# A change to a kernel

A Trainium2 kernel in raw Bass. Each change is traced through the code before it is run; then its result is given, and at the end why.

## The inputs

From the reference program:

~~~python
kernel_name = 'mk_macaron_d1_jaxref_r4_f051a0'
_drawn_inputs = setup_inputs
def setup_inputs(seed: int=0):
    np.random.seed(seed)
    _w = jnp.asarray
    def _L0_attn_setup():
        import jax, jax.numpy as jnp
        import numpy as np
        B, T, D = (2, 512, 512)
        QH, KVH = (16, 4)
        HD = D // QH
        def rotate_half(x):
            d = x.shape[-1] // 2
            return jnp.concatenate([-x[..., d:], x[..., :d]], axis=-1)
        def rope_tables(head_dim, seq_len, theta=10000.0):
            freqs = 1.0 / theta ** (jnp.arange(0, head_dim, 2, dtype=jnp.float32) / head_dim)
            t = jnp.arange(seq_len, dtype=jnp.float32)
            ang = t[:, None] * freqs[None, :]
            cos = jnp.tile(jnp.cos(ang), (1, 2))
            sin = jnp.tile(jnp.sin(ang), (1, 2))
            return (cos, sin)
        def apply_rope(x, cos, sin):
            c = cos[None, None, :, :]
            s = sin[None, None, :, :]
            return x * c + rotate_half(x) * s
        key = jax.random.key(seed)
        kx, kq, kk, kv, ko = jax.random.split(key, 5)
        scale = D ** (-0.5)
        return {'x': jax.random.normal(kx, (B, T, D), dtype=jnp.float32), 'wq': jax.random.normal(kq, (D, D), dtype=jnp.float32) * scale, 'wk': jax.random.normal(kk, (D, KVH * HD), dtype=jnp.float32) * scale, 'wv': jax.random.normal(kv, (D, KVH * HD), dtype=jnp.float32) * scale, 'wo': jax.random.normal(ko, (D, D), dtype=jnp.float32) * scale}
    _L0_attn_in = _L0_attn_setup()
    def _L0_ffn_setup():
        import jax, jax.numpy as jnp
        import numpy as np
        N_EXPERTS = 8
        TOP_K = 2
        D_MODEL = 512
        D_FF = 256
        BATCH, SEQ = (2, 512)
        def _trunc_normal(key, shape, fan_in):
            std = jnp.sqrt(1.0 / 3.0) / jnp.sqrt(float(fan_in))
            return jax.random.truncated_normal(key, -2.0, 2.0, shape, dtype=jnp.float32) * std
        key = jax.random.key(seed)
        kx, kr, k1, k2, k3 = jax.random.split(key, 5)
        x = jax.random.normal(kx, (BATCH, SEQ, D_MODEL), dtype=jnp.float32)
        router_w = jax.random.uniform(kr, (N_EXPERTS, D_MODEL), dtype=jnp.float32, minval=-1.0, maxval=1.0) / jnp.sqrt(float(D_MODEL))
        w1 = _trunc_normal(k1, (N_EXPERTS, D_MODEL, D_FF), D_MODEL)
        w2 = _trunc_normal(k2, (N_EXPERTS, D_MODEL, D_FF), D_MODEL)
        w3 = _trunc_normal(k3, (N_EXPERTS, D_FF, D_MODEL), D_FF)
        return {'x': x, 'router_w': router_w, 'w1': w1, 'w2': w2, 'w3': w3}
    _L0_ffn_in = _L0_ffn_setup()
    _d = {'L0_attn_x': _L0_attn_in['x'], 'L0_attn_wq': _L0_attn_in['wq'], 'L0_attn_wk': _L0_attn_in['wk'], 'L0_attn_wv': _L0_attn_in['wv'], 'L0_attn_wo': _L0_attn_in['wo'], 'L0_ffn_router_w': _L0_ffn_in['router_w'], 'L0_ffn_w1': _L0_ffn_in['w1'], 'L0_ffn_w2': _L0_ffn_in['w2'], 'L0_ffn_w3': _L0_ffn_in['w3']}
    _x0 = _d['L0_attn_x']
    _d['L0_attn_x'] = jax.random.normal(jax.random.fold_in(jax.random.key(seed), 1), (1, 2048, 512), dtype=_x0.dtype)
    del _x0
    return _d
def setup_inputs(seed=0):
    import zlib
    import numpy as np
    out = dict(_drawn_inputs(seed))
    spreads = {}
    factors = {}
    for name, (base, spread) in spreads.items():
        noise = np.random.default_rng([zlib.crc32(name.encode()), seed]).standard_normal(out[name].shape)
        drawn = base * np.exp(spread * noise) if base else spread * noise
        out[name] = jnp.asarray(drawn.astype(out[name].dtype))
    for name, factor in factors.items():
        out[name] = (out[name] * factor).astype(out[name].dtype)
    return out
~~~

## The kernel

This version passes the check below. Parts that the changes do not touch are left out, as marked.

~~~python
from contextlib import ExitStack
import concourse.bass as bass
from concourse import mybir
P = 128
T = 2048
D = 512
NT = T // P
NE = 8
FF = 256
NJ = 39
NS = NJ * P
RW = 516
QH = 16
HD = 32
KVH = 4
NB = 4
BQ = 512
F32 = mybir.dt.float32
F32R = mybir.dt.float32r
BF16 = mybir.dt.bfloat16
I32 = mybir.dt.int32
U32 = mybir.dt.uint32
ALU = mybir.AluOpType
ACT = mybir.ActivationFunctionType
AX = mybir.AxisListType
C_ID = 0
C_PAD = 128
C_IOTA = 130
C_TRI8 = C_IOTA + P
C_THR = C_TRI8 + 64
C_IOTAJ = C_THR + 16
C_TOK = C_IOTAJ + NJ * NE
C_SEL = C_TOK + 2 * NT
C_HOT = C_SEL + 512
C_ZERO = C_HOT + 40
CW = C_ZERO + 512
CB_U = 0
CB_ONE = 128
CB_MASK = 256
CBW = 768
KB1 = 1024
BASE = 16640
# ... lines 43 to 46 left out
A_K = Q0 + 128 * KB1
A_V = A_K + 32 * KB1
A_T = A_V + 8 * KB1
E_SMALL = A_V + 2752
E_BIG = E_SMALL + 8000
KEEP = 222912
NG = 4
class Queue:
    def __init__(self, nc, ctx, eng, name):
        self.e = eng
        self.s = ctx.enter_context(nc.semaphore(f"s_{name}"))
        self.n = 0
        self.seen = {}
    def need(self, *marks):
        for m in marks:
            if m is not None and self.seen.get(m[0].name, 0) < m[1]:
                self.e.wait_ge(m[0], m[1])
                self.seen[m[0].name] = m[1]
    def mark(self, ins):
        self.n += 1
        ins.then_inc(self.s, 1)
        return (self.s, self.n)
class Landing:
    def __init__(self, nc, ctx, name):
        self.s = ctx.enter_context(nc.semaphore(f"d_{name}"))
        self.n = 0
    def mark(self, ins):
        self.n += 16
        ins.then_inc(self.s, 16)
        return (self.s, self.n)
class Prog:
    pass
def setup(nc, ctx):
    g = Prog()
    g.nc = nc
    g.ctx = ctx
    g.pe = Queue(nc, ctx, nc.tensor, "pe")
    g.act = Queue(nc, ctx, nc.scalar, "act")
    g.dve = Queue(nc, ctx, nc.vector, "dve")
    g.pool = Queue(nc, ctx, nc.gpsimd, "pool")
    g.sp = Queue(nc, ctx, nc.sync, "sp")
    g.bank = [ctx.enter_context(nc.psum_tensor(f"bank{i}", [P, 2, 512], F32)) for i in range(4)]
    g.land = {}
    return g
def land(g, name):
    if name not in g.land:
        g.land[name] = Landing(g.nc, g.ctx, name)
    return g.land[name]
def bk(g, i):
    return g.bank[i // 2][:, i % 2, :]
class Area:
    def __init__(self, g, at, end):
        self.g, self.at, self.end = g, at, end
    def __call__(self, name, shape, dt=F32):
        n = 2 if dt == BF16 else 4
        for d in shape[1:]:
            n *= d
        t = self.g.nc.alloc_sbuf_tensor_at(name, shape, dt, offset=self.at)
        self.at += -(-n // 32) * 32
        assert self.at <= self.end, (name, self.at, self.end)
        return t
class Banks:
    def __init__(self, ids):
        self.ids, self.free, self.n = ids, [None] * len(ids), 0
    def take(self):
        self.n = (self.n + 1) % len(self.ids)
        return self.n, self.ids[self.n], self.free[self.n]
def rstd_of(g, var_eps, sd, y, t, ready):
    dve, act, nc = g.dve, g.act, g.nc
    act.need(ready)
    m = act.mark(nc.scalar.activation(sd, var_eps, ACT.Sqrt))
    dve.need(m)
    m = dve.mark(nc.vector.reciprocal(y, sd))
    dve.need(m)
    m = dve.mark(nc.vector.tensor_tensor(t, y, y, ALU.mult))
    dve.need(m)
    m = dve.mark(nc.vector.tensor_tensor(t, t, var_eps, ALU.mult))
    dve.need(m)
    m = dve.mark(nc.vector.tensor_scalar(t, t, -0.5, 1.5, ALU.mult, ALU.add))
    dve.need(m)
    return dve.mark(nc.vector.tensor_tensor(y, y, t, ALU.mult))
class Router:
    def __init__(self, g, f, area, small, xnd, RT, nx):
# ... lines 130 to 132 left out
        self.st = small(f"st{f}", [P, 4, 6])
        self.mv = small(f"mv{f}", [P, 4, 2])
        self.sm = small(f"sm{f}", [P, 4, 4])
        self.M8 = small(f"M8{f}", [P, NT, 8])
        self.I8 = small(f"I8{f}", [P, NT, 8], U32)
        self.m_xn = [None] * NT
        self.m_store = [None] * 4
        self.m_tr = [None] * NT
# ... lines 141 to 144 left out
    def norm(self, q, x4, ready, c0=0, c1=4):
        for c in range(c0, c1):
            self.stats(x4, ready[min(c - c0, len(ready) - 1):][:1], c)
        self.solve(q, c0, c1)
        for c in range(c0, c1):
            self.scale(q, x4, c)
    def stats(self, x4, ready, c):
        dve = self.g.dve
        dve.need(*ready)
        self.m_st = dve.mark(self.g.nc.vector.bn_stats(self.st[:, c, :], x4[:, c, :]))
    def solve(self, q, c0, c1):
        g, nc, dve = self.g, self.g.nc, self.g.dve
        st, mv, sm = self.st, self.mv, self.sm
        dve.need(self.m_st)
        for c in range(c0, c1):
            m = dve.mark(nc.vector.bn_aggr(mv[:, c, :], st[:, c, :]))
        dve.need(m)
        m = dve.mark(nc.vector.tensor_scalar(sm[:, 0, c0:c1], mv[:, c0:c1, 1], 1e-5, None, ALU.add))
        m = rstd_of(g, sm[:, 0, c0:c1], sm[:, 1, c0:c1], sm[:, 2, c0:c1], sm[:, 3, c0:c1], m)
        old = q - self.nx
        dve.need(m, self.m_store[old] if old >= 0 else None, self.m_tr[4 * old + 3] if old >= 0 else None)
    def scale(self, q, x4, c):
        g, nc, dve = self.g, self.g.nc, self.g.dve
        o = 4 * q % (4 * self.nx)
        self.m_xn[4 * q + c] = dve.mark(nc.vector.tensor_scalar(
            self.XN[:, o + c, :], x4[:, c, :], self.mv[:, c, 0:1], self.sm[:, 2, c:c + 1], ALU.subtract, ALU.mult))
        if c == 3:
            g.sp.need(self.m_xn[4 * q + 3])
            self.m_store[q] = land(g, f"xn{self.f}_{q % self.nx}").mark(nc.sync.dma_start(
                self.xnd[512 * q:512 * q + 512, :].rearrange("(i p) d -> p i d", p=P), self.XN[:, o:o + 4, :]))
    def turn(self, i, banks):
        g, nc, pe, act = self.g, self.g.nc, self.g.pe, self.g.act
        n, w, free = banks.take()
        pe.need(self.m_xn[i], free, g.m_const)
        for k in range(4):
            ins = nc.tensor.transpose(bk(g, w)[:, k * P:k * P + P], self.XN[:, i % (4 * self.nx), k * P:k * P + P],
                                      g.K[:, C_ID:C_ID + P])
        self.m_tr[i] = pe.mark(ins)
        act.need(self.m_tr[i], self.m_lt[i // 4 - 1] if i >= 4 else None)
        self.m_xT[i] = banks.free[n] = act.mark(nc.scalar.copy(self.xT[:, i % 4, :], bk(g, w)))
    def logits(self, q, banks):
        g, nc, pe, dve = self.g, self.g.nc, self.g.pe, self.g.dve
        n, w, free = banks.take()
# ... lines 188 to 195 left out
        banks.free[n] = dve.mark(nc.vector.tensor_copy(self.xT[:, 0, 0:P], bk(g, w)[:, 0:P]))
# ... lines 197 to 199 left out
        n, w, free = banks.take()
# ... lines 201 to 209 left out
        banks.free[n] = self.m_ix[4 * q + 3]
def route(g, f, R, after, K, m_k, then, then2):
    nc, pe, act, dve, sp = g.nc, g.pe, g.act, g.dve, g.sp
    big = Area(g, E_BIG, KEEP)
    LL = big(f"LL{f}", [P, 2 * NT, P])
    HV = big(f"HV{f}", [P, 2 * NT, 3, NJ])
    small = Area(g, E_SMALL, E_BIG)
    IF = small(f"IF{f}", [P, 2, NT])
    OH = small(f"OH{f}", [P, 2, NT, NE])
    A = small(f"A{f}", [P, NT, NE], BF16)
# ... lines 220 to 224 left out
    SL = small(f"SL{f}", [P, NT, NE])
    SF = small(f"SF{f}", [P, 2 * NT])
    SI = small(f"SI{f}", [P, 2 * NT], I32)
    HI = small(f"HI{f}", [P, 2, 2 * NT], I32)
    HF = small(f"HF{f}", [P, 2, 2 * NT])
    cj = small(f"cj{f}", [P, NJ, NE])
    EF = small(f"EF{f}", [P, NJ])
    EI = small(f"EI{f}", [P, NJ], I32)
    wd = small(f"wd{f}", [P, 4, NT])
    WV = small(f"WV{f}", [P, 2, NT])
    TF = small(f"TF{f}", [P, NJ])
    TD = small(f"TD{f}", [P, NJ])
    TK = small(f"TK{f}", [P, NJ], U32)
    DI = small(f"DI{f}", [P, NJ], U32)
    DW = small(f"DW{f}", [P, NJ])
    M8, I8 = R.M8, R.I8
    dve.need(R.m_ix[NT - 1], *after)
    m_d = dve.mark(nc.vector.tensor_tensor(wd[:, 0, :], M8[:, :, 1], M8[:, :, 0], ALU.subtract))
    act.need(m_d)
    m_e = act.mark(nc.scalar.activation(wd[:, 1, :], wd[:, 0, :], ACT.Exp))
# ... lines 245 to 249 left out
    dve.need(m)
    m_A = dve.mark(nc.vector.tensor_tensor(A[:], OH[:, 0, :, :], OH[:, 1, :, :], ALU.add))
    then(m_A)
    pe.need(m_A, *after)
    one = g.KB[:, CB_ONE:CB_ONE + P]
# ... lines 255 to 268 left out
    dve.need(m)
    m = dve.mark(nc.vector.tensor_reduce(tl[:], cm[:], AX.X, ALU.add))
    dve.need(m)
    m = dve.mark(nc.vector.tensor_tensor(
        c8[:], K[:, C_TRI8:C_TRI8 + 64].rearrange("p (a b) -> p a b", b=NE),
        tl[:].unsqueeze(1).to_broadcast([P, NE, NE]), ALU.mult))
    dve.need(m)
    m_ba = dve.mark(nc.vector.tensor_reduce(ba[:], c8[:], AX.X, ALU.add))
    dve.need(m_ba, m_rk)
    m = dve.mark(nc.vector.scalar_tensor_tensor(
        out=SL[:], in0=ba[:].unsqueeze(1).to_broadcast([P, NT, NE]), scalar=128.0,
        in1=bk(g, 0)[:, 0:P].rearrange("p (i e) -> p i e", e=NE), op0=ALU.mult, op1=ALU.add))
    dve.need(m)
    for k in range(2):
        m = dve.mark(nc.vector.tensor_tensor(OH[:, k], SL[:], OH[:, k], ALU.mult))
    dve.need(m)
    m = dve.mark(nc.vector.tensor_reduce(SF[:].rearrange("p (k i) -> p k i", k=2), OH[:], AX.X, ALU.add))
    dve.need(m)
    m = dve.mark(nc.vector.tensor_copy(SI[:], SF[:]))
# ... lines 288 to 292 left out
    dve.need(m_e)
    m = dve.mark(nc.vector.tensor_scalar(wd[:, 2, :], wd[:, 1, :], 1.0, None, ALU.add))
    dve.need(m)
    m = dve.mark(nc.vector.reciprocal(wd[:, 3, :], wd[:, 2, :]))
    dve.need(m)
    m = dve.mark(nc.vector.tensor_tensor(wd[:, 0, :], wd[:, 1, :], wd[:, 3, :], ALU.mult))
    nc.vector.tensor_scalar(WV[:, 0, :], wd[:, 3, :], 0.5, None, ALU.mult)
    dve.need(m)
    m_w = dve.mark(nc.vector.tensor_scalar(WV[:, 1, :], wd[:, 0, :], 0.5, None, ALU.mult))
    dve.need(m_hf, m_w)
    iot = K[:, C_IOTA:C_IOTA + P]
    for r in range(2):
# ... lines 305 to 309 left out
        nc.vector.tensor_tensor(HV[:, v, 0, :], HV[:, v, 2, :],
                                K[:, C_TOK:C_TOK + NT].unsqueeze(2).to_broadcast([P, NT, NJ]), ALU.mult)
        m_hv = dve.mark(nc.vector.tensor_tensor(
            HV[:, v, 1, :], HV[:, v, 2, :], WV[:, r, :].unsqueeze(2).to_broadcast([P, NT, NJ]), ALU.mult))
        for q in range(2 * r, 2 * r + 2):
            m_ll = dve.mark(nc.vector.tensor_tensor(
# ... lines 316 to 322 left out
    then2()
    m_en = dve.mark(nc.vector.tensor_tensor(en[:], ba[:], tl[:], ALU.add))
    dve.need(m_en)
    m = dve.mark(nc.vector.tensor_tensor(
        cj[:], K[:, C_IOTAJ:C_IOTAJ + NJ * NE].rearrange("p (j e) -> p j e", e=NE),
        en[:].unsqueeze(1).to_broadcast([P, NJ, NE]), ALU.is_ge))
    dve.need(m)
    m = dve.mark(nc.vector.tensor_reduce(EF[:], cj[:], AX.X, ALU.add))
    dve.need(m)
    m = dve.mark(nc.vector.tensor_scalar(EF[:], EF[:], float(NE - 1), None, ALU.min))
# ... lines 333 to 338 left out
    m = dve.mark(nc.vector.tensor_scalar(TD[:], ps[:, 2 * NJ:3 * NJ], K[:, C_PAD + 1:C_PAD + 2], K[:, C_PAD:C_PAD + 1],
                                         ALU.mult, ALU.add))
    dve.need(m)
    m_TK = dve.mark(nc.vector.tensor_copy(TK[:], TF[:]))
    m_DI = dve.mark(nc.vector.tensor_tensor(DI[:], TD[:], TF[:], ALU.add))
    return TK, DI, DW, EI, m_TK, m_DI, m_EI
def experts(g, f, acc, acc_ready, xnd, W, routed, m_store):
    nc, pe, act, dve, pool = g.nc, g.pe, g.act, g.dve, g.pool
    TK, DI, DW, EI, m_TK, m_DI, m_EI = routed
    ident = g.K[:, C_ID:C_ID + P]
    t = Area(g, E_BIG, KEEP)
    XG = t(f"XG{f}", [P, NG, D])
    XH = t(f"XH{f}", [P, D], F32R)
    XL = t(f"XL{f}", [P, D], F32R)
    XHf = XH[:].bitcast(F32)
    G1 = t(f"G1{f}", [P, FF])
    GG = t(f"GG{f}", [P, FF])
    GH = t(f"GH{f}", [P, FF], F32R)
    GL = t(f"GL{f}", [P, FF], F32R)
    GHf = GH[:].bitcast(F32)
    DH = t(f"DH{f}", [P, 2, D], F32R)
    DL = t(f"DL{f}", [P, 2, D], F32R)
    DHf = DH[:].bitcast(F32)
    Y = t(f"Y{f}", [P, 3, D])
# ... lines 363 to 376 left out
    at = lambda ms, j: ms[j] if 0 <= j < len(ms) else None
    def gather(j):
        pool.need(m_TK, m_DI, *m_store, at(m_T, j - NG))
        m_xg[j] = land(g, f"xg{j % NG}").mark(nc.gpsimd.indirect_dma_start(
            out=XG[:, j % NG, :], out_offset=None, in_=xnd[:, :],
            in_offset=bass.IndirectOffsetOnAxis(ap=TK[:, j:j + 1], axis=0)))
    def transp(j):
        pe.need(m_xg[j], at(m_xl, j - 1), m_DI)
        for k in range(4):
            ins = nc.tensor.transpose(bk(g, 0)[:, k * P:k * P + P], XG[:, j % NG, k * P:k * P + P], ident)
        m_T[j] = pe.mark(ins)
        act.need(m_T[j], at(m_H, j - 1))
        m_xh[j] = act.mark(nc.scalar.copy(XH[:], bk(g, 0)))
        dve.need(m_xh[j], at(m_H, j - 1))
        m_xl[j] = dve.mark(nc.vector.tensor_tensor(XL[:], bk(g, 0), XHf, ALU.subtract))
    def up(j):
        pe.need(m_EI, *W.m_hi)
# ... lines 394 to 405 left out
        dve.need(m, at(m_G, j - 1))
        m_gg[j] = dve.mark(nc.vector.tensor_tensor(GG[:], G1[:], bk(g, 2 + j % 2)[:, FF:2 * FF], ALU.mult))
    def gtr(j):
        pe.need(m_gg[j], at(m_gl, j - 1))
        for k in range(2):
            ins = nc.tensor.transpose(bk(g, 1)[:, k * P:k * P + P], GG[:, k * P:k * P + P], ident)
        m_G[j] = pe.mark(ins)
        act.need(m_G[j], at(m_Yp, j - 1))
        m_gh[j] = act.mark(nc.scalar.copy(GH[:], bk(g, 1)[:, 0:FF]))
        dve.need(m_gh[j], at(m_Yp, j - 1))
        m_gl[j] = dve.mark(nc.vector.tensor_tensor(GL[:], bk(g, 1)[:, 0:FF], GHf, ALU.subtract))
    def split(j):
        act.need(m_EI, W.m_down, at(m_Yp, j - 1))
        ea = nc.scalar.value_load(EI[0:1, j:j + 1], min_val=0, max_val=NE - 1)
        dve.need(m_EI, W.m_down, at(m_Yp, j - 1))
        ed = nc.vector.value_load(EI[0:1, j:j + 1], min_val=0, max_val=NE - 1)
        for k in range(2):
            m = act.mark(nc.scalar.copy(DH[:, k, :], W.W3[:, bass.ds(ea * 1024 + k * 512, 512)]))
            dve.need(m)
            m_dl[j] = dve.mark(nc.vector.tensor_tensor(
                DL[:, k, :], W.W3[:, bass.ds(ed * 1024 + k * 512, 512)], DHf[:, k, :], ALU.subtract))
    def down(j):
        pe.need(m_gl[j], m_dl[j], at(m_Y, j - 2))
# ... lines 429 to 433 left out
        dve.need(m_Yp[j], at(m_add, j - 3))
        m_Y[j] = dve.mark(nc.vector.tensor_scalar(Y[:, j % 3, :], bk(g, 4 + j % 2), DW[:, j:j + 1], None, ALU.mult))
        pool.need(m_Y[j], at(m_add, j - 1), *acc_ready)
        m_add[j] = land(g, f"add{f}").mark(nc.gpsimd.indirect_dma_start(
            out=acc[:, :], out_offset=bass.IndirectOffsetOnAxis(ap=DI[:, j:j + 1], axis=0),
            in_=Y[:, j % 3, :], in_offset=None, compute_op=ALU.add))
    for j in range(NG - 1):
        gather(j)
    acc_ready = acc_ready(m_xg[NG - 2])
    transp(0)
    for j in range(NJ + 1):
# ... lines 445 to 453 left out
        if j >= 1:
            down(j - 1)
    return m_add[NJ - 1]
class Tops:
    def __init__(self, g, Qs, Ks, small):
        self.g, self.Qs, self.Ks = g, Qs, Ks
        self.md = [g.nc.dram_tensor(f"top_{b}", [32, BQ], F32, kind="Internal").ap() for b in range(NB)]
        self.PM = small("PM", [P, 64, 4])
        self.mT = small("mT", [32, BQ], F32R)
        self.M2 = small("M2", [P, 4, 2, QH], F32R)
        self.NM = small("NM", [P, 64])
        self.spare = Banks([5, 6, 7])
        self.m_mt = None
        self.m_m = [None] * NB
    def of(self, b):
        return [(b, h, c, k) for h in range(QH) for c in range(4) for k in range(b + 1)]
    def top(self, b, h, c, k):
        g, nc, pe, dve, spare = self.g, self.g.nc, self.g.pe, self.g.dve, self.spare
        i, w, free = spare.take()
        n = BQ if k < b else (c + 1) * P
        pe.need(free)
        m = pe.mark(nc.tensor.matmul(bk(g, w)[:, 0:n], self.Qs[b][0:96, h, c * P:c * P + P],
                                     self.Ks[0:96, h // 4, k * BQ:k * BQ + n], start=True, stop=True))
        dve.need(m, self.m_mt)
        dst = self.PM[:, h * 4 + c, k:k + 1]
        if k < b:
            spare.free[i] = dve.mark(nc.vector.tensor_reduce(dst, bk(g, w)[:, 0:n], AX.X, ALU.max))
        else:
            spare.free[i] = dve.mark(nc.vector.tensor_tensor_reduce(
                out=bk(g, w)[:, 0:n], in0=bk(g, w)[:, 0:n], in1=g.KB[:, CB_MASK + BQ - n:CB_MASK + BQ], scale=1.0,
                scalar=-3.0e38, op0=ALU.add, op1=ALU.max, accum_out=dst))
    def turn(self, b):
        g, nc, pe, dve, sp, spare = self.g, self.g.nc, self.g.pe, self.g.dve, self.g.sp, self.spare
        NM, M2, mT = self.NM, self.M2, self.mT
        M2f = M2[:].bitcast(F32)
        dve.need(spare.free[spare.n])
        m = dve.mark(nc.vector.tensor_reduce(NM[:], self.PM[:, :, 0:b + 1], AX.X, ALU.max, negate=True))
        dve.need(m, self.m_mt)
        nm = NM[:].rearrange("p (h c) -> p c h", c=4)
        m = dve.mark(nc.vector.tensor_copy(M2[:, :, 0, :], nm))
        dve.need(m)
        m = dve.mark(nc.vector.tensor_tensor(M2[:, :, 1, :], nm, M2f[:, :, 0, :], ALU.subtract))
        i, w, free = spare.take()
        pe.need(m, free)
        for c in range(4):
            ins = nc.tensor.transpose(bk(g, w)[0:32, c * P:c * P + P],
                                      M2f[:, c, :, :].rearrange("p a h -> p (a h)"), g.K[:, C_ID:C_ID + P])
        self.m_mt = pe.mark(ins)
        dve.need(self.m_mt, self.m_m[b - 1] if b else None)
        spare.free[i] = dve.mark(nc.vector.tensor_copy(mT[:], bk(g, w)[0:32, :]))
        sp.need(spare.free[i])
        m = land(g, "md").mark(nc.sync.dma_start(self.md[b], mT[:].bitcast(F32)))
        sp.need(m)
        self.m_m[b] = land(g, f"m{b}").mark(nc.sync.dma_start(
            self.Qs[b][96:98, :, :].bitcast(F32), self.md[b].rearrange("(a h) n -> a h n", a=2)))
def project(g, x1, x1_done, wq, wk, wv, rope, state, tops):
    nc, pe, act, dve, pool, sp = g.nc, g.pe, g.act, g.dve, g.pool, g.sp
    ident = g.K[:, C_ID:C_ID + P]
    Qs, Ks, V = state
    t = Area(g, A_T, KEEP)
    WQ = t("WQ", [P, 4, 768])
    X = t("XA", [P, 3, D])
    cs = t("cs", [P, 3, 64])
    xT = t("xTA", [P, D])
    t1 = t("t1", [P, 640])
    t2 = t("t2", [P, 640])
    N = t("NA", [P, 20, 96], F32R)
    st = t("stA", [P, 6])
    mv = t("mvA", [P, 3, 2])
    sm = t("smA", [P, 4])
    Nf = N[:].bitcast(F32)
    late = Area(g, Q3, A_K)
    WH = late("WQH", [P, 4, 768], F32R)
    WL = late("WQL", [P, 4, 768], F32R)
    XH = late("XHA", [P, 2, D], F32R)
    XL = late("XLA", [P, 2, D], F32R)
    in_parts = lambda i: 1 <= i < 12
    for q in (sp, dve, act, pe, pool):
        q.need(*x1_done)
    m_x = [None] * NT
    m_cs = [None] * NT
    m_xT = [None] * NT
    m_xl = [None] * NT
    m_tr = [None] * NT
    m_P = [None] * NT
    m_rope = [None] * NT
    m_v = [None] * NT
    m_N = [None] * NT
    m_T = [None] * NT
    m_ev = {}
    m_xn = [None] * NT
    at = lambda ms, j: ms[j] if 0 <= j < len(ms) else None
    hd = lambda ap: ap.rearrange("p (h d) -> p h d", d=HD)
    m_one = pool.mark(nc.gpsimd.memset(Ks[96:98, :, :].bitcast(F32), 1.0))
    def load(i):
        b = i % 3
        sp.need(at(m_tr, i - 3), at(m_rope, i - 3))
        m_x[i] = land(g, f"xa{b}").mark(nc.sync.dma_start(X[:, b, :], x1[i * P:i * P + P, :]))
        m_cs[i] = land(g, f"cs{b}").mark(nc.sync.dma_start(cs[:, b, :], rope[i * P:i * P + P, :]))
    def norm(i):
        b = i % 3
        dve.need(m_x[i])
        m = dve.mark(nc.vector.bn_stats(st[:], X[:, b, :]))
        dve.need(m)
        m = dve.mark(nc.vector.bn_aggr(mv[:, b, :], st[:]))
        dve.need(m)
        m = dve.mark(nc.vector.tensor_scalar(sm[:, 0:1], mv[:, b, 1:2], 1e-5, None, ALU.add))
        m = rstd_of(g, sm[:, 0:1], sm[:, 1:2], sm[:, 2:3], sm[:, 3:4], m)
        dve.need(m)
        m_xn[i] = dve.mark(nc.vector.tensor_scalar(X[:, b, :], X[:, b, :], mv[:, b, 0:1], sm[:, 2:3],
                                                   ALU.subtract, ALU.mult))
    def transp(i):
        pe.need(m_xn[i], at(m_xT, i - 1), at(m_xl, i - 1))
        for k in range(4):
            ins = nc.tensor.transpose(bk(g, 4)[:, k * P:k * P + P], X[:, i % 3, k * P:k * P + P], ident)
        m_tr[i] = pe.mark(ins)
        act.need(m_tr[i], at(m_P, i - 1))
        m_xT[i] = act.mark(nc.scalar.copy(XH[:, i % 2, :] if in_parts(i) else xT[:], bk(g, 4)))
    def low_part(i):
        dve.need(m_xT[i], at(m_P, i - 2))
        m_xl[i] = dve.mark(nc.vector.tensor_tensor(XL[:, i % 2, :], bk(g, 4), XH[:, i % 2, :].bitcast(F32), ALU.subtract))
    ahead = tops.of(0)
    def fill(i):
        if i > 4 and ahead:
            pe.need(m_ev[(3, 0)], m_ev[(3, 1)], m_ev[(3, 2)], m_ev[(3, 3)], m_ev[(3, 4)])
            tops.top(*ahead.pop(0))
    def qkv(i):
        pe.need(m_w, m_xT[i], at(m_rope, i - 2), at(m_v, i - 2))
        if in_parts(i):
            passes = ((XH[:, i % 2, :], WH), (XH[:, i % 2, :], WL), (XL[:, i % 2, :], WH))
        else:
            passes = ((xT[:], WQ),)
        total = 8 * len(passes)
        done = 0
        for j, (part, w) in enumerate(passes):
            if in_parts(i):
                pe.need((m_wh, m_wl, m_xl[i])[j])
            for o, n in ((0, 512), (512, 256)):
                for k in range(4):
                    ins = nc.tensor.matmul(g.bank[i % 2][:, o // 512, 0:n], part[:, k * P:k * P + P], w[:, k, o:o + n],
                                           start=(j == 0 and k == 0), stop=(j == len(passes) - 1 and k == 3))
                    done += 1
                    if (total - done) % (total // 8) == 0 and done > total // 4:
                        m_P[i] = pe.mark(ins)
                        fill(i)
    def rope_split(i):
        b = i % 3
        flat = g.bank[i % 2][:].rearrange("p a n -> p (a n)")
        qk = hd(flat[:, 0:640])
        turn = lambda lo: cs[:, b, lo:lo + 16].unsqueeze(1).to_broadcast([P, 20, 16])
        dve.need(m_P[i], m_cs[i], at(m_N, i - 1))
        nc.vector.tensor_tensor(hd(t1[:]), qk, cs[:, b, 0:32].unsqueeze(1).to_broadcast([P, 20, HD]), ALU.mult)
        nc.vector.tensor_tensor(hd(t2[:])[:, :, 0:16], qk[:, :, 16:32], turn(32), ALU.mult)
        m_rope[i] = dve.mark(nc.vector.tensor_tensor(hd(t2[:])[:, :, 16:32], qk[:, :, 0:16], turn(48), ALU.mult))
        act.need(m_rope[i])
        m_v[i] = act.mark(nc.scalar.copy(V[:, i, :], flat[:, 640:768]))
        dve.need(m_rope[i])
        m_r = dve.mark(nc.vector.tensor_tensor(t1[:], t1[:], t2[:], ALU.add))
        if in_parts(i + 1):
            low_part(i + 1)
        r = hd(t1[:])
        act.need(m_r, at(m_T, i - 1))
        nc.scalar.copy(N[:, 0:16, 0:64].rearrange("p h (a d) -> p h a d", a=2),
                       r[:, 0:16, :].unsqueeze(2).to_broadcast([P, 16, 2, HD]))
        m_hi = act.mark(nc.scalar.copy(N[:, 16:20, :].rearrange("p h (a d) -> p h a d", d=HD)[:, :, 0:3:2, :],
                                       r[:, 16:20, :].unsqueeze(2).to_broadcast([P, 4, 2, HD])))
        if i + 2 < NT:
            norm(i + 2)
        dve.need(m_r, m_hi, at(m_T, i - 1))
        nc.vector.tensor_tensor(N[:, 0:16, 64:96], r[:, 0:16, :], Nf[:, 0:16, 0:32], ALU.subtract)
        m_N[i] = dve.mark(nc.vector.tensor_tensor(N[:, 16:20, 32:64], r[:, 16:20, :], Nf[:, 16:20, 0:32],
                                                  ALU.subtract))
    ring = tops.spare
    def stack(i):
        pe.need(m_N[i])
        for q in range(5):
            n, w, free = ring.take()
            pe.need(free)
            for h in range(4):
                ins = nc.tensor.transpose(bk(g, w)[0:96, h * P:h * P + P], Nf[:, 4 * q + h, :], ident)
            m_T[i] = pe.mark(ins)
            src = bk(g, w)[0:96, :].rearrange("p (h n) -> p h n", h=4)
            if q < 4:
                dst = Qs[i // 4][0:96, 4 * q:4 * q + 4, (i % 4) * P:(i % 4) * P + P]
            else:
                dst = Ks[0:96, :, i * P:i * P + P]
            act.need(m_T[i])
            ring.free[n] = m_ev[(i, q)] = act.mark(nc.scalar.copy(dst, src))
    load(0)
    for ap, o, n in ((wq, 0, 512), (wk, 512, 128), (wv, 640, 128)):
        m_w = land(g, "wqkv").mark(nc.sync.dma_start(WQ[:, :, o:o + n], ap.rearrange("(k p) n -> p k n", p=P)))
    load(1)
    load(2)
    norm(0)
    norm(1)
    transp(0)
    for o, n in ((0, 512), (512, 256)):
        act.need(m_w)
        m_wh = act.mark(nc.scalar.copy(WH[:, :, o:o + n], WQ[:, :, o:o + n]))
        pool.need(m_w, m_wh, m_one)
        m_wl = pool.mark(nc.gpsimd.tensor_tensor(WL[:, :, o:o + n], WQ[:, :, o:o + n], WH[:, :, o:o + n].bitcast(F32),
                                                 ALU.subtract))
    for i in range(NT + 1):
        if i < NT:
            qkv(i)
        if i == NT:
            while ahead:
                tops.top(*ahead.pop(0))
            tops.turn(0)
        if i + 1 < NT:
            transp(i + 1)
        if i >= 1:
            stack(i - 1)
        if i < NT:
            rope_split(i)
        if i + 3 < NT:
            load(i + 3)
    return [m_one, m_v[NT - 1], *tops.spare.free] + [m_ev[(NT - 1, q)] for q in range(5)]
def attend(g, state, tops, ready, x1, wo, out, make_router, load_up, W):
    nc, pe, act, dve, pool, sp = g.nc, g.pe, g.act, g.dve, g.pool, g.sp
    ident = g.K[:, C_ID:C_ID + P]
    Qs, Ks, V = state
    t = Area(g, A_T, KEEP)
    WO = t("WO", [P, 4, D])
    pp_at = t.at
    PP = [t(f"PP{i}", [P, 2, BQ]) for i in range(3)]
    OTs = [t("OT0", [P, 4, BQ])]
    RC = t("RC", [P, BQ])
    SH = t("SH", [P, C_ZERO - C_SEL])
    spare = tops.spare
    m_m = tops.m_m
    low = Area(g, Q0, Q1)
    m_R4 = {}
    XO = low("XO", [P, 4, D])
    OTs.append(low("OT1", [P, 4, BQ]))
    R = make_router(low, t)
    scale = float(HD) ** -0.5
    for q in (sp, dve, act, pe, pool):
        q.need(*ready)
    m_wo = land(g, "wo").mark(nc.sync.dma_start(WO[:], wo.rearrange("(k p) n -> p k n", p=P)))
    m_sh = land(g, "sh").mark(nc.sync.dma_start(SH[:], g.consts[:, C_SEL:C_ZERO]))
    units = [(b, p, k) for b in range(NB - 1) for p in range(8) for k in range(4 * b + 4)]
    uid = {u: n for n, u in enumerate(units)}
    m_S = {}
    m_E = {}
    m_P = {}
    m_free = {}
    m_norm = [None] * NB
    m_rc = [None] * NB
    m_rs = [None] * NB
    m_proj = [None] * NB
    m_add = [[None] * 4 for _ in range(NB)]
    m_x2 = [None] * NB
    def first(b, k):
        return max(0, k - 4 * b) * P
    def score(u):
        b, p, k = u
        n = uid[u]
        o = first(b, k)
        ps = g.bank[n % 2]
        pe.need(m_m[b], m_E.get(n - 2))
        for h in range(2):
            ins = nc.tensor.matmul(ps[:, h, o:BQ], Ks[0:98, p // 2, k * P:k * P + P],
                                   Qs[b][0:98, 2 * p + h, o:BQ], start=True, stop=True)
        m_S[n] = pe.mark(ins)
        act.need(m_S[n], m_P.get(n - 3))
        m_E[n] = act.mark(nc.scalar.activation(PP[n % 3][:, :, o:BQ], ps[:, :, o:BQ], ACT.Exp, scale=scale))
        if k >= 4 * b:
            pool.need(m_E[n])
            m_mask[n] = pool.mark(nc.gpsimd.affine_select(
                out=PP[n % 3][:, :, o:o + P], in_=PP[n % 3][:, :, o:o + P], pattern=[[0, 2], [1, P]],
                compare_op=ALU.is_ge, fill=0.0, base=0, channel_multiplier=-1))
    m_mask = {}
    def weigh(u):
        b, p, k = u
        n = uid[u]
        o = first(b, k)
        q = p // 2
        last = k == 4 * b + 3
        pe.need(m_E[n], m_mask.get(n), m_sh, m_free.get((b, p - 1) if p else (b - 1, 7)),
                m_rc[b - 1] if b else None)
        for h in range(2):
            nc.tensor.matmul(bk(g, 4)[32 * h:32 * h + 32, o:BQ], V[:, k, q * HD:q * HD + HD],
                             PP[n % 3][:, h, o:BQ], start=(k == 0), stop=last)
        for h in range(2):
            ins = nc.tensor.matmul(bk(g, 4)[64 + 32 * h:96 + 32 * h, o:BQ], SH[:, 519 - p:551 - p],
                                   PP[n % 3][:, h, o:BQ], start=(k == 0 and p == 0), stop=(last and p == 7))
        m_P[n] = pe.mark(ins)
        if last:
            act.need(m_P[n], m_proj[b - 2] if b > 1 else None)
            vo = 64 * (p % 2)
            m_free[(b, p)] = act.mark(nc.scalar.copy(OTs[b % 2][vo:vo + 64, q, :], bk(g, 4)[0:64, :]))
            if p == 7:
                act.need(m_rs[b - 1] if b else None)
                m_rc[b] = act.mark(nc.scalar.copy(RC[64:128, :], bk(g, 4)[64:128, :]))
    def invert(b, lo, hi):
        dve.need(m_rc[b])
        m_rs[b] = dve.mark(nc.vector.reciprocal(RC[64:128, lo:hi], RC[64:128, lo:hi]))
    def even(b, q):
        i, w, free = spare.take()
        pe.need(free, m_rs[b])
        m_rs[b] = pe.mark(nc.tensor.matmul(bk(g, w), SH[64:128, q * P:q * P + P], RC[64:128, :], start=True, stop=True))
        dve.need(m_rs[b], m_free[(b, 7)])
        m_norm[b] = spare.free[i] = dve.mark(nc.vector.tensor_tensor(OTs[b % 2][:, q, :], OTs[b % 2][:, q, :], bk(g, w), ALU.mult))
    def residual(b):
        sp.need(m_S[uid[(0, 7, 3)]], R.m_xn[4 * b - 1] if b else None, m_x2[b - 1] if b else None)
        return land(g, "xo").mark(nc.sync.dma_start(
            XO[:], x1[BQ * b:BQ * b + BQ, :].rearrange("(i p) d -> p i d", p=P)))
    def proj(b, c, m_xo):
        i, w, free = spare.take()
        pe.need(free, m_wo, m_norm[b] if b < NB - 1 else m_out[(3, c)])
        for k in range(4):
            ins = nc.tensor.matmul(bk(g, w), OTs[b % 2][:, k, c * P:c * P + P], WO[:, k, :], start=(k == 0), stop=(k == 3))
        m_proj[b] = pe.mark(ins)
        dve.need(m_proj[b], m_xo)
        m_add[b][c] = spare.free[i] = dve.mark(nc.vector.tensor_tensor(XO[:, c, :], bk(g, w), XO[:, c, :], ALU.add))
    def store(b):
        sp.need(m_add[b][3])
        m_x2[b] = land(g, "x2").mark(nc.sync.dma_start(
            out[BQ * b:BQ * b + BQ, :].rearrange("(i p) d -> p i d", p=P), XO[:]))
    def finish(b, m_xo):
        todo = [lambda c=c: invert(b, c * P, c * P + P) for c in range(4)]
        todo += [lambda q=q: even(b, q) for q in range(4)]
        todo += [lambda c=c: proj(b, c, m_xo) for c in range(4)]
        todo += [lambda c=c: R.stats(XO, m_add[b], c) for c in range(4)]
        todo += [lambda: (store(b), R.solve(b, 0, 4))]
        todo += [lambda c=c: R.scale(b, XO, c) for c in range(4)]
        for c in range(4):
            todo.append(lambda c=c: R.turn(4 * b + c, spare))
        return todo + [lambda: R.logits(b, spare), lambda: R.best(b, spare)]
    def finish_last(b, m_xo):
        for c in range(6):
# ... lines 786 to 788 left out
            if c >= 2:
                R.turn(4 * b + c - 2, spare)
            if c < 4:
                W.high(c, m_R4[3])
                W.low(c, pool)
        R.logits(b, spare)
        R.best(b, spare)
        store(b)
    n = 0
    extra = []
    for b in range(NB - 1):
        mine = [u for u in units if u[0] == b]
        ahead = tops.of(b + 1)
        stops = 2 * (len(mine) - 6)
        done = 0
        def fill(stop):
            nonlocal done
            want = min(len(ahead), -(-len(ahead) * stop // stops))
            while done < want:
                tops.top(*ahead[done])
                done += 1
        for j, u in enumerate(mine):
# ... lines 811 to 819 left out
            if j == len(mine) - 5:
                tops.turn(b + 1)
            n += 1
    weigh(units[-2])
# ... lines 824 to 830 left out
    CH = [[big(f"CH{e}{i}", [P, 4, BQ]) for i in range(2)] for e in range(2)]
# ... lines 832 to 834 left out
    m_old = m_P[n - 1]
    for q in (act, dve, pool, sp):
        q.need(m_old)
    m_ones = dve.mark(nc.vector.memset(ones[:], 1.0))
    pe.need(*spare.free)
    spare.ids, spare.free, spare.n = [5], [None], 0
    KT = 4 * NB
    unit4 = [(q, k) for q in range(4) for k in range(KT)]
# ... lines 843 to 851 left out
    def score4(n, h):
# ... lines 853 to 857 left out
        for j in range(2):
            ins = nc.tensor.matmul(ps[:, j, o:BQ], Ks[0:98, q, k * P:k * P + P],
                                   Qs[b][0:98, 4 * q + 2 * h + j, o:BQ], start=True, stop=True)
        m = pe.mark(ins)
        act.need(m, m_W4.get(n - 5), m_A4.get(n - 5))
        m_E4[(n, h)] = m_set[i] = act.mark(nc.scalar.activation(P4[n % 5][:, 2 * h:2 * h + 2, o:BQ], ps[:, :, o:BQ], ACT.Exp,
                                                     scale=scale))
    def collect4(n):
        q, k = unit4[n]
        o = first(b, k)
        if k >= 4 * b:
            pool.need(m_E4[(n, 1)])
            m_M4[n] = pool.mark(nc.gpsimd.affine_select(
                out=P4[n % 5][:, :, o:o + P], in_=P4[n % 5][:, :, o:o + P], pattern=[[0, 4], [1, P]],
                compare_op=ALU.is_ge, fill=0.0, base=0, channel_multiplier=-1))
        e = 0 if k in (0,1,3,5,7,9) and n < 60 else 1
        if n > 60:
            return
        new = (e, q) not in m_link
        eng, op = ((pool, nc.gpsimd), (dve, nc.vector))[1 if new else e]
        eng.need(m_E4[(n, 1)], m_M4.get(n))
        to, add = CH[e][q % 2], P4[n % 5]
        if new:
            eng.need(m_R4.get(q - 2))
            ins = op.tensor_copy(to[:], add[:])
        else:
            eng.need(m_link[(e, q)])
            ins = op.tensor_tensor(to[:, :, o:BQ], to[:, :, o:BQ], add[:, :, o:BQ], ALU.add)
        m_A4[n] = m_link[(e, q)] = eng.mark(ins)
    def weigh4(n):
        q, k = unit4[n]
        o = first(b, k)
        pe.need(m_E4[(n, 1)], m_M4.get(n), m_cp.get(q - 1))
        for h in range(4):
            ins = nc.tensor.matmul(bk(g, 4)[32 * h:32 * h + 32, o:BQ], V[:, k, q * HD:q * HD + HD],
                                   P4[n % 5][:, h, o:BQ], start=(k == 0), stop=(k == KT - 1))
        m_W4[n] = pe.mark(ins)
        if k == KT - 1:
            act.need(m_W4[n], m_proj[b - 2])
            m_cp[q] = act.mark(nc.scalar.copy(OTs[b % 2][:, q, :], bk(g, 4)))
    def even4(q, lo, hi):
        i, w = sums_at[q]
        dve.need(m_R4[q], m_cp[q], m_rs[b - 1])
        m = spare.free[i] = dve.mark(nc.vector.reciprocal(RC[:, lo:hi], bk(g, w)[:, lo:hi]))
        dve.need(m)
        o = OTs[b % 2][:, q, lo:hi]
        return dve.mark(nc.vector.tensor_tensor(o, o, RC[:, lo:hi], ALU.mult))
    def sums4(q):
        i, w, free = spare.take()
        sums_at[q] = (i, w)
        pe.need(m_link[(0, q)], m_link[(1, q)], m_ones, free)
        for e in range(2):
            for h in range(4):
                ins = nc.tensor.matmul(bk(g, w)[32 * h:32 * h + 32, :], ones[:], CH[e][q % 2][:, h, :],
                                       start=(e == 0), stop=(q < 3 and e == 1))
        m_R4[q] = pe.mark(ins)
    def rest4(n):
        o = first(b, unit4[n][1])
        for h in range(4):
            ins = nc.tensor.matmul(bk(g, sums_at[3][1])[32 * h:32 * h + 32, o:BQ], ones[:], P4[n % 5][:, h, o:BQ],
                                   start=False, stop=(n == 63))
        m_R4[3] = pe.mark(ins)
# ... lines 920 to 941 left out
    for c in range(4):
        m_out[(3, c)] = even4(3, c * P, c * P + P)
    spare.ids, spare.free, spare.n = [6, 7, 4], [m_E4[(63, 1)], m_E4[(63, 1)], m_cp[3]], 2
    finish_last(b, m_xo)
    return R, m_x2
class Weights:
    def __init__(self, g, f, at_hi, at_up, at_down):
        alloc = g.nc.alloc_sbuf_tensor_at
        self.g, self.f = g, f
        self.WH = alloc(f"WH{f}", [P, NE * 2048], F32R, offset=at_hi)
        self.WR = alloc(f"WR{f}", [P, NE * 2048], F32, offset=at_up)
        self.WL = alloc(f"WL{f}", [P, NE * 2048], F32R, offset=at_up)
        self.W3 = alloc(f"W3_{f}", [P, NE * 1024], F32, offset=at_down)
        self.m_up = [None] * NE
        self.m_hi = [None] * NE
        self.m_lo = [None] * NE
        self.m_down = None
    def load_up(self, eng, w1, w2):
        for e in range(NE):
            for h, w in enumerate((w1, w2)):
                self.m_up[e] = land(self.g, f"w{self.f}_{e}").mark(eng.dma_start(
                    self.WR[:, e * 2048:e * 2048 + 2048].rearrange("p (k h f) -> p k h f", k=4, h=2)[:, :, h, :],
                    w[e].rearrange("(k p) f -> p k f", p=P)))
    def load_down(self, eng, w3):
        for e in range(NE):
            self.m_down = land(self.g, f"w3_{self.f}").mark(eng.dma_start(
                self.W3[:, e * 1024:e * 1024 + 1024].rearrange("p (k n) -> p k n", k=2),
                w3[e].rearrange("(k p) n -> p k n", p=P)))
    def high(self, e, *room):
        g = self.g
        c = slice(e * 2048, e * 2048 + 2048)
        g.act.need(self.m_up[e], *room)
        self.m_hi[e] = g.act.mark(g.nc.scalar.copy(self.WH[:, c], self.WR[:, c]))
    def low(self, e, q):
        c = slice(e * 2048, e * 2048 + 2048)
        q.need(self.m_hi[e])
        self.m_lo[e] = q.mark(q.e.tensor_tensor(self.WL[:, c], self.WR[:, c], self.WH[:, c].bitcast(F32), ALU.subtract))
def build(nc, a, out, parts="fAF"):
    ctx = ExitStack()
    with ctx:
        g = setup(nc, ctx)
        pe, sp, act, dve, pool = g.pe, g.sp, g.act, g.dve, g.pool
        x = a["L0_attn_x"].rearrange("b t d -> (b t) d")
        xnd = [nc.dram_tensor(f"xn_{f}", [T, D], F32, kind="Internal").ap() for f in range(2)]
        x1 = nc.dram_tensor("x1", [T + P, D], F32, kind="Internal").ap()
        x1 = out if parts == "f" else x1
        ctx.enter_context(nc.sbuf_tensor("fence", [P, (229344 - BASE) // 4 - 8], F32))
# ... lines 989 to 992 left out
        RT = keep("RT", [P, 4 * HD])
        W = Weights(g, 0, Q0, Q2, A_K)
        low = Area(g, Q0, Q2)
        X = low("X0", [P, NT, D])
        R = Router(g, 0, low, low, xnd[0], RT, 2)
# ... lines 998 to 1009 left out
        K = nc.alloc_sbuf_tensor_at("KF0", [P, C_SEL], F32, offset=A_V)
        m_k = land(g, "k0").mark(nc.sync.dma_start(K[:], a["consts"][:, 0:C_SEL]))
        pool.need(m_x[NT - 1])
        W.load_up(nc.gpsimd, a["L0_ffn_w1"], a["L0_ffn_w2"])
        W.load_down(nc.gpsimd, a["L0_ffn_w3"])
        banks = Banks(list(range(8)))
        for q in range(5):
# ... lines 1017 to 1024 left out
        def start_sums(m):
            sp.need(m)
            for q in range(4):
                m_acc = land(g, "acc").mark(nc.sync.dma_start(x1[512 * q:512 * q + 512, :], x[512 * q:512 * q + 512, :]))
            m_dump = land(g, "dump").mark(nc.sync.dma_start(x1[T:T + P, :], zero))
            if parts != "f":
                m_dump = land(g, "dump").mark(nc.sync.dma_start(out[T:T + P, :], zero))
            return [m_acc, m_dump]
        free = [R.m_xn[NT - 1], R.m_lt[3], *R.m_store]
        for e in range(4):
            W.high(e, R.m_xn[NT - 1])
            W.low(e, pool)
        def split(m):
            for e in range(4, NE):
                W.high(e, m, *free)
        routed = route(g, 0, R, [R.m_xn[NT - 1], *banks.free], K, m_k, split, lambda: W.low(4, dve))
        for e in range(5, NE):
            W.low(e, dve)
        m_f1 = experts(g, 0, x1, start_sums, xnd[0], W, routed, R.m_store)
        if parts == "f":
            sp.need(m_f1)
            return
        Qs = [nc.alloc_sbuf_tensor_at(f"Qs{b}", [P, QH, BQ], F32R, offset=Q0 + 32 * KB1 * b) for b in range(NB)]
        Ks = nc.alloc_sbuf_tensor_at("Ks", [P, KVH, T], F32R, offset=A_K)
        V = nc.alloc_sbuf_tensor_at("V", [P, NT, P], F32, offset=A_V)
        tops = Tops(g, Qs, Ks, keep)
        ready = project(g, x1, [m_f1], a["L0_attn_wq"], a["L0_attn_wk"], a["L0_attn_wv"], a["rope"], (Qs, Ks, V),
                        tops)
        W = Weights(g, 1, Q3, Q1, Q0)
        K = nc.alloc_sbuf_tensor_at("KF1", [P, C_SEL], F32, offset=A_V)
        m_k = []
        def load_up(ready):
            sp.need(ready)
            m_k.append(land(g, "k1").mark(nc.sync.dma_start(K[:], a["consts"][:, 0:C_SEL])))
            W.load_up(nc.sync, a["L0_ffn_w1"], a["L0_ffn_w2"])
        R, m_x2 = attend(g, (Qs, Ks, V), tops, ready, x1, a["L0_attn_wo"], out,
                         lambda area, small: Router(g, 1, area, small, xnd[1], RT, 1), load_up, W)
        def load_down(m):
            sp.need(m, m_x2[-1], *R.m_store)
            W.load_down(nc.sync, a["L0_ffn_w3"])
            for e in range(4, NE):
                W.high(e)
            for e in range(4, NE - 1):
                W.low(e, pool)
        after = [R.m_xn[NT - 1], R.m_ix[NT - 1], R.m_lt[3]]
        routed = route(g, 1, R, after, K, m_k[0], load_down, lambda: W.low(7, dve))
        m_f2 = experts(g, 1, out, lambda m: m_x2, xnd[1], W, routed, R.m_store)
        sp.need(m_f2)
def consts():
# ... lines 1074 to 1087 left out
    k[:, C_HOT + 15:C_HOT + 40] = 1.0
    return k
def consts_b():
    import numpy as np
    from concourse import mybir as mb
    kb = np.zeros((P, CBW), np.float32)
    kb[:, CB_U:CB_U + P] = np.triu(np.ones((P, P)), 1)
    kb[:, CB_ONE:CB_ONE + P] = 1.0
    kb[:, CB_MASK + 384:CB_MASK + 512] = np.triu(np.full((P, P), -1e30), 1)
    return kb.astype(mb.dt.np(mb.dt.bfloat16))
def rope_table():
    import numpy as np
    fr = np.float32(1.0) / np.float32(10000.0) ** (np.arange(0, HD, 2, dtype=np.float32) / np.float32(HD))
    ang = np.arange(T, dtype=np.float32)[:, None] * fr[None, :].astype(np.float32)
    c, s = np.cos(ang), np.sin(ang)
    return np.concatenate([c, c, -s, s], axis=1).astype(np.float32)
def router_rows(w):
    import numpy as np
    r = np.zeros((D, HD), np.float32)
    r[:, 0:NE] = np.asarray(w).T
    return r
def kernel(**inputs):
    import numpy as np
# ... lines 1111 to 1119 left out
    aps = {n: nc.dram_tensor(n, v.shape, mb.dt.from_np(v.dtype), kind="ExternalInput").ap() for n, v in arrays.items()}
    out = nc.dram_tensor("out", [T + P, D], mb.dt.float32, kind="ExternalOutput").ap()
    build(nc, aps, out)
    r = run_bass_kernel_spmd(nc, [arrays], core_ids=[0])
    return r.results[0]["out"][:T].reshape(1, T, D)
~~~

## The check

Each version is built for the chip and then run in the instruction-level simulator with its race detector on. The run must end, and the outputs must be finite and agree with the reference within bounds. A version can fail by a data race, a semaphore race, a deadlock, NaN or inf, wrong values, a read of memory that it has not written, or a refusal by the build. The simulator fills memory that was never written with NaN and refuses most reads of bytes that still belong to an earlier tile. The race detector takes semaphore waits and drains, with what follows from them, as order. Queue order serves between TensorE's matmuls and transposes, except in the row-tile case below; on another engine it does not order a compute instruction's write after an earlier compute instruction's read, whatever the distance. It also counts as data races, when nothing orders them, two engines on one PSUM bank and 32-partition quadrant, reads included; two matmuls from different row tiles of one tiling mode into one bank and quadrant; and two Pool instructions in which different Q7 cores both read or both write the same 16 partitions, the cores being counted from each operand's start partition. A wait on an engine's compute instruction covers its earlier compute instructions. Most reads of SBUF or PSUM bytes last written under another tensor's name are refused, padding included.

## Change 1, to the kernel above

~~~diff
--- before.py
+++ after.py
@@ -542,9 +542,10 @@
     m_T = [None] * NT
     m_ev = {}
     m_xn = [None] * NT
+    m_sd = [None] * NT
     at = lambda ms, j: ms[j] if 0 <= j < len(ms) else None
     hd = lambda ap: ap.rearrange("p (h d) -> p h d", d=HD)
-    m_one = pool.mark(nc.gpsimd.memset(Ks[96:98, :, :].bitcast(F32), 1.0))
+    m_one = [None]
     def load(i):
         b = i % 3
         sp.need(at(m_tr, i - 3), at(m_rope, i - 3))
@@ -557,11 +558,25 @@
         dve.need(m)
         m = dve.mark(nc.vector.bn_aggr(mv[:, b, :], st[:]))
         dve.need(m)
+        dve.need(m, at(m_xn, i - 1))
         m = dve.mark(nc.vector.tensor_scalar(sm[:, 0:1], mv[:, b, 1:2], 1e-5, None, ALU.add))
-        m = rstd_of(g, sm[:, 0:1], sm[:, 1:2], sm[:, 2:3], sm[:, 3:4], m)
-        dve.need(m)
-        m_xn[i] = dve.mark(nc.vector.tensor_scalar(X[:, b, :], X[:, b, :], mv[:, b, 0:1], sm[:, 2:3],
-                                                   ALU.subtract, ALU.mult))
+        act.need(m)
+        m_sd[i] = act.mark(nc.scalar.activation(sm[:, 1:2], sm[:, 0:1], ACT.Sqrt))
+    def scale(i):
+        b = i % 3
+        v, sd, y, u = (sm[:, j:j + 1] for j in range(4))
+        dve.need(m_sd[i])
+        m = dve.mark(nc.vector.reciprocal(y, sd))
+        pool.need(m, *m_one)
+        m = pool.mark(nc.gpsimd.tensor_tensor(u, y, y, ALU.mult))
+        pool.need(m)
+        m = pool.mark(nc.gpsimd.tensor_tensor(u, u, v, ALU.mult))
+        pool.need(m)
+        m = pool.mark(nc.gpsimd.tensor_scalar(u, u, -0.5, 1.5, ALU.mult, ALU.add))
+        pool.need(m)
+        m = pool.mark(nc.gpsimd.tensor_tensor(y, y, u, ALU.mult))
+        pool.need(m)
+        m_xn[i] = pool.mark(nc.gpsimd.tensor_scalar(X[:, b, :], X[:, b, :], mv[:, b, 0:1], y, ALU.subtract, ALU.mult))
     def transp(i):
         pe.need(m_xn[i], at(m_xT, i - 1), at(m_xl, i - 1))
         for k in range(4):
@@ -623,6 +638,11 @@
         nc.vector.tensor_tensor(N[:, 0:16, 64:96], r[:, 0:16, :], Nf[:, 0:16, 0:32], ALU.subtract)
         m_N[i] = dve.mark(nc.vector.tensor_tensor(N[:, 16:20, 32:64], r[:, 16:20, :], Nf[:, 16:20, 0:32],
                                                   ALU.subtract))
+        if i + 2 < NT:
+            scale(i + 2)
+        if i == 2:
+            pool.need(m_xn[i + 2])
+            m_one[0] = pool.mark(nc.gpsimd.memset(Ks[96:98, :, :].bitcast(F32), 1.0))
     ring = tops.spare
     def stack(i):
         pe.need(m_N[i])
@@ -645,12 +665,14 @@
     load(1)
     load(2)
     norm(0)
+    scale(0)
     norm(1)
+    scale(1)
     transp(0)
     for o, n in ((0, 512), (512, 256)):
         act.need(m_w)
         m_wh = act.mark(nc.scalar.copy(WH[:, :, o:o + n], WQ[:, :, o:o + n]))
-        pool.need(m_w, m_wh, m_one)
+        pool.need(m_w, m_wh)
         m_wl = pool.mark(nc.gpsimd.tensor_tensor(WL[:, :, o:o + n], WQ[:, :, o:o + n], WH[:, :, o:o + n].bitcast(F32),
                                                  ALU.subtract))
     for i in range(NT + 1):
@@ -668,7 +690,7 @@
             rope_split(i)
         if i + 3 < NT:
             load(i + 3)
-    return [m_one, m_v[NT - 1], *tops.spare.free] + [m_ev[(NT - 1, q)] for q in range(5)]
+    return [*m_one, m_v[NT - 1], *tops.spare.free] + [m_ev[(NT - 1, q)] for q in range(5)]
 def attend(g, state, tops, ready, x1, wo, out, make_router, load_up, W):
     nc, pe, act, dve, pool, sp = g.nc, g.pe, g.act, g.dve, g.pool, g.sp
     ident = g.K[:, C_ID:C_ID + P]
~~~

### Trace

1. The hunks, in order.
 - H1: adds the list `m_sd`; `m_one` becomes `[None]`, and the memset of `Ks[96:98]` leaves the start of `project`.
 - H2: `norm(i)` gains a DVE wait on `m_xn[i-1]` and stops after the Sqrt on ACT. New `scale(i)`: reciprocal on DVE, then four `[P,1]` Pool operations on `sm` and a Pool `tensor_scalar` over `X[:, b, :]`, marked `m_xn[i]`.
 - H3: `rope_split(i)` ends with `scale(i + 2)`. At `i == 2` the Pool waits on `m_xn[4]` and issues the memset.
 - H4: prologue is norm(0), scale(0), norm(1), scale(1). The `WL` operation no longer waits on `m_one`.
 - H5: the return list unpacks `*m_one`.

2. H1, Python scoping. `m_one[0] = ...` inside `rope_split` is item assignment on the enclosing list, so no local variable is made. `*m_one` gives `None` until i=2, and `need` skips `None`. The loop reaches i=2 because NT=16, so a real mark stands in the list at the return.

3. H2, names against slots. `v, sd, y, u = (sm[:, j:j + 1] for j in range(4))`: v is column 0 (variance+eps, DVE), sd column 1 (Sqrt, ACT), y column 2, u column 3. `smA` is `[P, 4]`, so all four fit. The sequence is y=1/sd, u=y², u=u·v, u=1.5-0.5u, y=y·u. That equals `rstd_of`, and X then gets (X-mean)·y. The arithmetic is unchanged.

4. Reads after writes in scale(0). `act.need(m)` orders the Sqrt after v. `dve.need(m_sd[0])` orders the reciprocal after sd. `pool.need(m, *m_one)` waits for the reciprocal's DVE mark, which covers the earlier DVE work: v, `mv[:, 0, :]` and bn_stats' read of X. Each following Pool operation has `pool.need(m)` on the one before. The DMA into X is reached through `dve.need(m_x[0])`. Every operand has been written under its own name.

5. Can norm(1) overwrite `sm` while the Pool still uses trip 0's values?
 - v: `dve.need(m, at(m_xn, i - 1))` stands just before the write of column 0, and m_xn[0] is the Pool's last operation of scale(0), so its earlier reads of v are covered. ACT's read of v precedes m_sd[0], the reciprocal and m_xn[0].
 - sd: ACT waits on the DVE mark of norm(1)'s add, later on the DVE queue than reciprocal(0). The wait covers that read.
 - y: reciprocal(1) follows the same wait on m_xn[0], so the Pool's last read and write of y are done.
 - u: the Pool waited on the y multiply, which is the last reader of u in scale(0).

6. Middle trip, i=5, norm(7): `st` is rewritten by bn_stats(7) after bn_aggr(6) read it. norm(6) contains `dve.need(m)` on bn_aggr's mark, so the read was complete. `mv[:, 1, :]` (7%3) was last read by the Pool in scale(4); norm(6) waited on m_xn[5], which is later on the Pool than m_xn[4]. norm(7)'s own m_xn wait comes after bn_aggr, but the older wait is enough for three slots. Only the single-slot `sm` needs the newer one, and it has it.

7. The X buffers. `load(i)` waits `m_tr[i-3]`. The transposes waited `m_xn[i-3]`, now a Pool mark, so the DMA cannot overtake the Pool's in-place write. bn_stats' read is covered by the same chain. For load(3): m_tr[0] follows m_xn[0]. The rows of a later slot are never touched by an earlier scale.

8. Direct waits lost because m_xn moved from DVE to Pool: PE used to learn of DVE progress through it directly, and now learns of it through the Pool's wait on the reciprocal's mark.
 - Bank 4: `transp` still names `m_xT[i-1]` and `m_xl[i-1]`.
 - Banks 0 to 3 in `qkv` name `m_rope[i-2]` and `m_v[i-2]`.
 - Ring banks name `free`.
 - `N` is written by ACT after `m_T[i-1]`; those transposes follow `m_N[i-1]`, so the DVE reads of Nf are done.
 - `XH` slot i%2: low_part(i-2)'s read is reached through m_xl[i-1], m_tr[i], ACT.
 - `t1` and `t2`: `dve.need(..., at(m_N, i - 1))` covers their DVE reads, and the ACT reads end by m_hi, waited before m_N.
 None of them leaned on the old mark.

9. The memset and the Q7 cores. Counted from its start partition, the memset puts partitions 96-97 on core 0, while a `[P, ...]` operation puts them on core 6. The Trainium skill says consecutive Pool instructions are not a barrier between Q7 cores. So a wait is needed on each side.
 Before: `pool.need(m_xn[4])` directly precedes the memset, m_xn[4] is the newest Pool mark, and it covers the `WL` writes and scales 0 to 4.
 After: the next Pool instruction is scale(5)'s first multiply, with `pool.need(m, *m_one)` now holding the memset's mark. Both sides are ordered. Dropping `m_one` at `WL` is harmless because the memset has not been issued by then.

10. The memset's bytes. At i=2, ACT copies of `stack` write `Ks[0:96]`, and `tops.top` later reads `Ks[0:96]`; partitions 96-97 belong to neither. W3's old bytes there were released by `pool.need(*x1_done)`. The first printed reads of rows 96-97 are `Ks[0:98]` in `score`, after the `ready` list that holds `*m_one`. (`score4`'s body is partly left out.)

11. Does `ready` still cover the Pool's last work? m_one is now an early Pool mark (scale(15) comes later). But m_xn[15] → transp(15) → m_xT[15] → qkv(15) → rope_split(15) → m_N[15] → stack(15) → `m_ev[(15, q)]`, which are returned. WO and PP may therefore reuse A_T. The DVE reciprocal(15) is behind m_xn[15] as well.

12. Deadlock. `need` accepts only marks already created, so every wait points backward in build order. For i=5: DVE norm(7) waits m_xn[6], issued on the Pool at the end of rope_split(4). ACT's Sqrt(7) follows m_hi(5), which needs m_r(5) and m_T[4]; both precede norm(7). DVE's wait on m_sd[7] follows m_N(5). load(7) was issued in trip 4 and waits m_tr[4] and m_rope[4]. No cycle can be formed. The last scale is scale(15) in trip 13; trips 14 and 15 skip norm and scale together.

13. Engine legality. All Pool operands are fp32 SBUF; none is in PSUM. Pool `tensor_tensor` is already used for WL. Pool `tensor_scalar` with two `[P,1]` fp32 scalars has no printed precedent. The Trainium skill gives Pool ordinary elementwise work but does not name this form, so a little build risk stays. No space is added.

14. Forecast: no fault was found. The riskiest new access is the memset on partition 96 amid full-width Pool work, closed by `pool.need(m_xn[i + 2])` before it and `pool.need(m, *m_one)` after it. Next comes the single-slot `sm` shared by three engines, closed by `dve.need(m, at(m_xn, i - 1))`. The version is expected to pass.

Verdict before the run: it passes the check (chance of passing: 88 in 100).

### Result

The version passed the check.

## Why change 1 passed

A near version failed with a data race:

~~~text
RaceCondition: Serialization hazard (Pool instruction with Q7 core 0 writing SBUF partitions 96-111 then Pool instruction with Q7 core 6 writing SBUF partitions 96-111): the earlier instruction is Pool instruction #112 and engine Pool is only synchronized with Pool instructions through #33 when the current instruction issues; two Q7 cores both reading, or both writing, the same 16 SBUF partitions at the same time can corrupt data and hang the Pool engine (seen on trn2 hardware). Make the Pool engine wait for the earlier instruction's completion before it issues the current one.
Earlier instruction:
[cut]
~~~

From that version to this one:

~~~diff
--- before.py
+++ after.py
@@ -546,5 +546,5 @@
     at = lambda ms, j: ms[j] if 0 <= j < len(ms) else None
     hd = lambda ap: ap.rearrange("p (h d) -> p h d", d=HD)
-    m_one = pool.mark(nc.gpsimd.memset(Ks[96:98, :, :].bitcast(F32), 1.0))
+    m_one = [None]
     def load(i):
         b = i % 3
@@ -568,5 +568,5 @@
         dve.need(m_sd[i])
         m = dve.mark(nc.vector.reciprocal(y, sd))
-        pool.need(m)
+        pool.need(m, *m_one)
         m = pool.mark(nc.gpsimd.tensor_tensor(u, y, y, ALU.mult))
         pool.need(m)
@@ -641,4 +641,7 @@
         if i + 2 < NT:
             scale(i + 2)
+        if i == 2:
+            pool.need(m_xn[i + 2])
+            m_one[0] = pool.mark(nc.gpsimd.memset(Ks[96:98, :, :].bitcast(F32), 1.0))
     ring = tops.spare
     def stack(i):
@@ -670,5 +673,5 @@
         act.need(m_w)
         m_wh = act.mark(nc.scalar.copy(WH[:, :, o:o + n], WQ[:, :, o:o + n]))
-        pool.need(m_w, m_wh, m_one)
+        pool.need(m_w, m_wh)
         m_wl = pool.mark(nc.gpsimd.tensor_tensor(WL[:, :, o:o + n], WQ[:, :, o:o + n], WH[:, :, o:o + n].bitcast(F32),
                                                  ALU.subtract))
@@ -688,5 +691,5 @@
         if i + 3 < NT:
             load(i + 3)
-    return [m_one, m_v[NT - 1], *tops.spare.free] + [m_ev[(NT - 1, q)] for q in range(5)]
+    return [*m_one, m_v[NT - 1], *tops.spare.free] + [m_ev[(NT - 1, q)] for q in range(5)]
 def attend(g, state, tops, ready, x1, wo, out, make_router, load_up, W):
     nc, pe, act, dve, pool, sp = g.nc, g.pe, g.act, g.dve, g.pool, g.sp
~~~

The place most easily broken is the memset of `Ks[96:98]` among full-width Pool work. Cores are counted from an operand's start partition, so the memset writes partitions 96-97 with Q7 core 0, while a `[P, ...]` operation writes them with core 6. The message states the rule: two cores writing the same 16 partitions need a wait on the earlier instruction's completion. The Trainium skill agrees that consecutive Pool instructions are no barrier between cores.

In the near version the memset was issued first in `project`, and `scale` had only `pool.need(m)`, where `m` is the DVE reciprocal. Inside `project` the wait on `m_one` stood only at `WL`, after scale(0) and scale(1). The message's #112, core 0 on 96-111, is likely that memset, and the later core-6 writer is likely scale(0)'s first multiply; Pool was synchronized only through #33.

Here the memset follows scale(4) in trip 2. `pool.need(m_xn[i + 2])` orders it after the earlier Pool work, and `pool.need(m, *m_one)` makes scale(5)'s first multiply, the next Pool instruction, wait for it. In the kernel before the change, `pool.need(m_w, m_wh, m_one)` protected the next Pool instruction.

The trace in hindsight. Step 9 decided it: it derived cores 0 and 6, found the wait on each side of the memset, and named scale(5)'s first multiply as the next Pool instruction; the near version's message shows the same pair of cores. Step 5 properly closes the other risk, the single-slot `sm`, by `dve.need(m, at(m_xn, i - 1))`. The pass settles step 13's doubt for this build: Pool `tensor_scalar` with two `[P,1]` scalars is accepted. Step 10 leans in part on the left-out lines of `score4`, and says so. Nothing was run on a chip.

To carry over. When elementwise work moves onto Pool beside an instruction whose operand starts at another partition, check the Pool instructions issued just before and after that one for a wait on the earlier one's completion; a wait on another engine's mark need not cover it.
